# Constant setup split between the Pool and Vector engines, and a single count per group on the LT hand-off semaphore, in a fused conditioned-residual LayerNorm kernel in raw Bass

A Trainium2 kernel in raw Bass, reviewed for correctness before it was run.

## The reference

~~~python
import numpy as np
import jax
import jax.numpy as jnp
def _softmax(x, axis=-1):
    return jax.nn.softmax(x, axis=axis)
def _gelu(x):
    return jax.nn.gelu(x, approximate=True)
def _silu(x):
    return jax.nn.silu(x)
def _sigmoid(x):
    return jax.nn.sigmoid(x)
def _layernorm(x, axis=-1, eps=1e-05):
    m = jnp.mean(x, axis=axis, keepdims=True)
    v = jnp.var(x, axis=axis, keepdims=True)
    return (x - m) / jnp.sqrt(v + eps)
def _scatter_add(tgt, idx, src, axis=0):
    return tgt.at[idx].add(src)
def _segment_sum(src, seg, n):
    return jax.ops.segment_sum(src, seg, n)
kernel_name = 'mk_cond_resid_d1_seqx_r2_f8b336'
def setup_inputs(seed: int=0):
    np.random.seed(seed)
    _w = jnp.asarray
    def _rec_inputs():
        import jax
        import jax.numpy as jnp
        _rk = jax.random.key(seed)
        x = -0.000125 + 0.9999 * jax.random.normal(jax.random.fold_in(_rk, 1), (4, 1024, 1024), jnp.float32)
        _lenS = 1024 - jax.random.randint(jax.random.fold_in(_rk, 7), (4,), 0, max(1, 1024 // 4) + 1, jnp.int32)
        _lenS2 = 1024 - jax.random.randint(jax.random.fold_in(_rk, 8), (4,), 0, max(1, 1024 // 4) + 1, jnp.int32)
        cond_2048 = 7.82532e-05 + 0.0100527 * jax.random.normal(jax.random.fold_in(_rk, 11), (4, 1024), jnp.float32)
        return (x, cond_2048)
    x, cond_2048 = _rec_inputs()
    def _L0_cond_setup():
        import jax, jax.numpy as jnp
        import numpy as np
        NUM_BLOCKS = 8
        NUM_LAYERS = 4
        EPS = 1e-06
        key = jax.random.key(seed)
        ks = jax.random.split(key, 6)
        B, S, H = (4, 2048, 1024)
        inputs = jax.random.normal(ks[0], (B, S, H), dtype=jnp.float32)
        query_vectors = jax.random.normal(ks[1], (NUM_LAYERS, H), dtype=jnp.float32) * 0.01
        lim = float(np.sqrt(6.0 / (H + H)))
        Wk = jax.random.uniform(ks[2], (H, H), minval=-lim, maxval=lim, dtype=jnp.float32)
        Wo = jax.random.uniform(ks[3], (H, H), minval=-lim, maxval=lim, dtype=jnp.float32)
        rms_weight = jnp.ones((H,), dtype=jnp.float32)
        ln_gamma = jnp.ones((H,), dtype=jnp.float32)
        ln_beta = jnp.zeros((H,), dtype=jnp.float32)
        return {'inputs': inputs, 'layer_idx': 1, 'rms_weight': rms_weight, 'query_vectors': query_vectors, 'Wk': Wk, 'Wo': Wo, 'ln_gamma': ln_gamma, 'ln_beta': ln_beta}
    _L0_cond_all = _L0_cond_setup()
    _L0_cond_in = {k: v for k, v in _L0_cond_all.items() if k in ('rms_weight', 'Wk', 'Wo', 'ln_gamma', 'ln_beta')}
    del _L0_cond_all
    return {'x': x, 'cond_2048': cond_2048, 'L0_cond_rms_weight': _L0_cond_in['rms_weight'], 'L0_cond_Wk': _L0_cond_in['Wk'], 'L0_cond_Wo': _L0_cond_in['Wo'], 'L0_cond_ln_gamma': _L0_cond_in['ln_gamma'], 'L0_cond_ln_beta': _L0_cond_in['ln_beta']}
def reference(x, cond_2048, L0_cond_rms_weight, L0_cond_Wk, L0_cond_Wo, L0_cond_ln_gamma, L0_cond_ln_beta):
    import jax
    import jax.numpy as jnp
    def _L0_cond_ref(inputs, layer_idx, rms_weight, query_vectors, Wk, Wo, ln_gamma, ln_beta):
        import jax, jax.numpy as jnp
        import numpy as np
        NUM_BLOCKS = 8
        NUM_LAYERS = 4
        EPS = 1e-06
        B, S, H = inputs.shape
        block_size = max(1, S // NUM_BLOCKS)
        n_blocks = S // block_size
        block_repr = inputs.reshape(B, n_blocks, block_size, H).sum(axis=2)
        keys = jnp.einsum('bnh,kh->bnk', block_repr, Wk)
        rms = jnp.sqrt(jnp.mean(keys * keys, axis=-1, keepdims=True) + EPS)
        keys = keys / rms * rms_weight
        q = query_vectors[layer_idx]
        scores = jnp.einsum('bnh,h->bn', keys, q)
        attn = jax.nn.softmax(scores, axis=-1)
        attended = jnp.einsum('bn,bnh->bh', attn, block_repr)
        attended = jnp.broadcast_to(attended[:, None, :], (B, S, H))
        proj = jnp.einsum('bsh,kh->bsk', attended, Wo)
        x = inputs + proj
        mu = jnp.mean(x, axis=-1, keepdims=True)
        var = jnp.mean((x - mu) ** 2, axis=-1, keepdims=True)
        out = (x - mu) / jnp.sqrt(var + EPS) * ln_gamma + ln_beta
        return out
    x = x + _L0_cond_ref(x, 1, L0_cond_rms_weight, cond_2048, L0_cond_Wk, L0_cond_Wo, L0_cond_ln_gamma, L0_cond_ln_beta)
    return x
_drawn_inputs = setup_inputs
def setup_inputs(seed=0):
    import zlib
    import numpy as np
    out = dict(_drawn_inputs(seed))
    spreads = {'L0_cond_rms_weight': (1.0, 0.6),
     'L0_cond_ln_gamma': (1.0, 0.2),
     'L0_cond_ln_beta': (0.0, 0.1)}
    factors = {}
    for name, (base, spread) in spreads.items():
        noise = np.random.default_rng([zlib.crc32(name.encode()), seed]).standard_normal(out[name].shape)
        drawn = base * np.exp(spread * noise) if base else spread * noise
        out[name] = jnp.asarray(drawn.astype(out[name].dtype))
    for name, factor in factors.items():
        out[name] = (out[name] * factor).astype(out[name].dtype)
    return out
~~~

## The kernel before

This version failed with a data race:

~~~text
RaceCondition: Serialization hazard (Pool instruction with Q7 core 6 writing SBUF partitions 96-111 then Pool instruction with Q7 core 0 writing SBUF partitions 96-111): the earlier instruction is Pool instruction #11 and engine Pool is only synchronized with Pool instructions through #5 when the current instruction issues; two Q7 cores both reading, or both writing, the same 16 SBUF partitions at the same time can corrupt data and hang the Pool engine (seen on trn2 hardware). Make the Pool engine wait for the earlier instruction's completion before it issues the current one.
Earlier instruction:
I-111 :  PL Memset out=[dt.float32@eps_col_set:[[1, 128], [1, 1]]] mode=Const constant=897988541  update:S[consts_done]++1
Current instruction:
I-112 :  PL Memset out=[dt.float32@ROWS_set+98432:[[1024, 1], [1, 128]]] mode=Const constant=1065353216  update:S[consts_done]++1
~~~

~~~python
import concourse.bass as bass
from concourse import mybir
from contextlib import ExitStack
F32 = mybir.dt.float32
BF16 = mybir.dt.bfloat16
ALU = mybir.AluOpType
ACT = mybir.ActivationFunctionType
AX = mybir.AxisListType
LAYER = 1
NUM_BLOCKS = 8
EPS = 1e-6
def kernel_body(
    nc: bass.Bass,
    x: bass.AP,
    cond: bass.AP,
    rms_weight: bass.AP,
    Wk: bass.AP,
    Wo: bass.AP,
    gamma: bass.AP,
    beta: bass.AP,
    out: bass.AP,
):
    B, S, H = x.shape
    P = 128
    NT = S // P
    HC = H // P
    HALF = H // 2
    QK = H // 4
    G = 4
    NG = NT // G
    KR = 32
    KU = 24
    ROW_M, ROW_ONE, ROW_P = 9, 18, 21
    assert S // NUM_BLOCKS == P and NT == 8 and HC == 8 and HALF == 512 and B == 4
    x_dram = x.rearrange("b (n p) h -> b p n h", p=P)
    out_dram = out.rearrange("b (n p) h -> p (b n) h", p=P)
    BLOCKS = [0, 2, 4, 6, 1, 3, 5, 7]
    wk_dram = Wk.rearrange("(k p) h -> p k h", p=P)
    wo_dram = Wo.rearrange("(k p) h -> p k h", p=P)
    with ExitStack() as ctx:
        def sb(name, shape, dt=F32):
            return ctx.enter_context(nc.sbuf_tensor(name, shape, dt))
        def pb(name, shape, dt=F32):
            return ctx.enter_context(nc.psum_tensor(name, shape, dt))
        def sem(name):
            return ctx.enter_context(nc.semaphore(name))
        X = sb("X", [P, B * NT * H])
        WkT = sb("WkT", [P, HC, H])
        WoT = sb("WoT", [P, HC, H])
        Pb = sb("Pb", [P, 2 * H])
        x2 = sb("x2", [P, 2, H])
        K3 = 3 * KR
        ROWS = sb("ROWS", [P, 2 * H], BF16)
        RA = ROWS[KR:2 * KR, 0:H]
        C_AT = (0, 2 * KR)
        rT = sb("rT", [P, HC, 32])
        RB = sb("RB", [P, HALF])
        LT = sb("LT", [K3, G * P], BF16)
        identF = sb("identF", [P, P])
        identB = sb("identB", [P, P], BF16)
        MC = sb("MC", [P, HC, KR], BF16)
        rowjunk = sb("rowjunk", [P, H], BF16)
        vv = sb("vv", [P, QK])
        fold = sb("fold", [P, 32])
        ones = sb("ones", [P, 35])
        qmask = sb("qmask", [P, 4])
        quad = WoT[0:4, 0, 0:P]
        attn = sb("attn", [P, P])
        GB = sb("GB", [P, 2, HC])
        gbp = sb("gbp", [P, 3, 2, HC], BF16)
        pp = sb("pp", [P, 2, HC])
        pd = sb("pd", [P, 2, HC])
        ppp = sb("ppp", [P, 3, 2, HC], BF16)
        eps_col = sb("eps_col", [P, 1])
        st = sb("st", [P, 2])
        sumP = sb("sumP", [P, 2])
        negx = sb("negx", [P, B * NT])
        negmu = sb("negmu", [P, B * NT])
        sqs = sb("sqs", [P, B * NT])
        r0 = sb("r0", [P, B * NT])
        var = sb("var", [P, G])
        nt1 = sb("nt1", [P, G])
        nt2 = sb("nt2", [P, G])
        RM = sb("RM", [P, G, 2])
        RMd = sb("RMd", [P, G, 2])
        SM = sb("SM", [P, G, KR], BF16)
        spare = ROWS[K3:K3 + 1, 0:H].bitcast(F32)
        arow = spare[:, 0:P]
        orow = spare[:, P:2 * P]
        row = spare[:, 2 * P:2 * P + 64]
        sc = [spare[:, 3 * P + 8 * i:3 * P + 8 * (i + 1)] for i in range(8)]
        acol = sb("acol", [P, 4])
        psA = pb("psA", [P, H])
        psC = pb("psC", [P, H])
        psB = pb("psB", [P, H])
        ps6 = pb("ps6", [P, HALF])
        ps7 = pb("ps7", [P, H], BF16)
        ps6h = ps6[:, :].bitcast(BF16)
        ps7f = ps7[:, :].bitcast(F32)
        psum_attn, psum_rows, psum_pt = ps7f[:, 0:P], ps7f[K3:K3 + 1, P:P + 64], ps7f[:, P + 64:P + 64 + HC]
        x_landed = [[sem(f"x_landed{b}_{f}") for f in range(2)] for b in range(B)]
        wk_landed = [sem(f"wk_landed{m}") for m in range(4)]
        wo_landed = [sem(f"wo_landed{m}") for m in range(4)]
        small_landed = sem("small_landed")
        stored = sem("stored")
        consts_done = sem("consts_done")
        const_step = sem("const_step")
        dconst = sem("dconst")
        gb_psum = sem("gb_psum")
        v_row = sem("v_row")
        ma_ready = sem("ma_ready")
        ra_psum = sem("ra_psum")
        w_psum = sem("w_psum")
        w_act = sem("w_act")
        w_dve = sem("w_dve")
        r_summed = sem("r_summed")
        r_copied = sem("r_copied")
        rt_psum = sem("rt_psum")
        rt_copied = sem("rt_copied")
        k_done = sem("k_done")
        v_done = sem("v_done")
        v_copied = sem("v_copied")
        kv_scored = sem("kv_scored")
        kk_summed = sem("kk_summed")
        rows_psum = sem("rows_psum")
        row_step = sem("row_step")
        row_act = sem("row_act")
        acol_psum = sem("acol_psum")
        pt_psum = sem("pt_psum")
        rc_psum = sem("rc_psum")
        rc_ready = sem("rc_ready")
        ones_ready = sem("ones_ready")
        rows_zeroed = sem("rows_zeroed")
        pb_psum = sem("pb_psum")
        p_halves = sem("p_halves")
        p_ready = sem("p_ready")
        nmu_step = sem("nmu_step")
        rowsum_done = sem("rowsum_done")
        x2_done = sem("x2_done")
        sq_done = sem("sq_done")
        r0_step = sem("r0_step")
        stat_step = sem("stat_step")
        lt_psum = sem("lt_psum")
        lt_ready = sem("lt_ready")
        a_ready = sem("a_ready")
        c_ready = sem("c_ready")
        mult_done = sem("mult_done")
        final_done = sem("final_done")
        N_CONST = 3
        ROW_STEPS = 20
        STAT_STEPS = 9
        BASE = {c: 7 * (c - 2) for c in range(1, B)}
        block = ctx.enter_context(nc.Block())
        def x_tile(b, j, lo=0, n=H):
            return X[:, bass.ds((b * NT + j) * H + lo, n)]
        @block.sync
        def _(sp):
            def stage(b):
                return X[:, b * NT * H:(b + 1) * NT * H].rearrange("p (n h) -> p n h", h=H)
            def load_x(b, f):
                n = slice(f * NT // 2, (f + 1) * NT // 2)
                sp.dma_start(stage(b)[:, n, :], x_dram[b][:, n, :]).then_inc(x_landed[b][f], 16)
            load_x(0, 0)
            for at, src in ((0, gamma), (HC, beta)):
                sp.dma_start(x2[at:at + HC, 0, 0:P], src.rearrange("(c p) -> c p", p=P)).then_inc(small_landed, 16)
            for at, src in ((0, cond[LAYER, :]), (QK, rms_weight)):
                sp.dma_start(x2[0:4, 1, at:at + QK], src.rearrange("(q k) -> q k", q=4)).then_inc(small_landed, 16)
            load_x(0, 1)
            for dram, at, landed in ((wk_dram, 2, wk_landed), (wo_dram, 3, wo_landed)):
                for m in range(4):
                    k0 = BLOCKS[2 * m]
                    sp.dma_start(stage(at)[:, k0:k0 + 3:2, :], dram[:, k0:k0 + 3:2, :]).then_inc(landed[m], 16)
            load_x(1, 0)
            load_x(1, 1)
            sp.wait_ge(w_psum, 2 * HC)
            load_x(2, 0)
            load_x(2, 1)
            sp.wait_ge(w_psum, 4 * HC)
            load_x(3, 0)
            load_x(3, 1)
            with sp.Fori(0, B * NT // 2 - 1) as i:
                sp.wait_ge(final_done, 2 * i + 2)
                sp.dma_start(out_dram[:, bass.ds(2 * i, 2), :],
                             X[:, bass.ds(2 * i * H, 2 * H)].rearrange("p (n h) -> p n h", h=H)).then_inc(stored, 16)
            for t in range(B * NT - 2, B * NT):
                sp.wait_ge(final_done, t + 1)
                sp.dma_start(out_dram[:, t, :], X[:, t * H:(t + 1) * H]).then_inc(stored, 16)
            sp.wait_ge(stored, 16 * (B * NT // 2 + 1))
        @block.gpsimd
        def _(pool):
            pool.memset(ones[:, :], 0.0).then_inc(const_step, 1)
            pool.wait_ge(const_step, 1)
            pool.memset(ones[:, 3:4], 1.0).then_inc(ones_ready, 1)
            pool.memset(ROWS[0:K3, :], 0.0).then_inc(rows_zeroed, 1)
            pool.memset(identF[:, :], 0.0).then_inc(const_step, 1)
            pool.memset(fold[:, :], 0.0).then_inc(const_step, 1)
            pool.memset(qmask[:, :], 1.0).then_inc(const_step, 1)
            pool.memset(eps_col[:, :], EPS).then_inc(consts_done, 1)
            pool.memset(orow, 1.0).then_inc(consts_done, 1)
            pool.memset(quad, 1.0).then_inc(const_step, 1)
            pool.wait_ge(const_step, 5)
            pool.affine_select(out=identF[:, :], in_=identF[:, :], compare_op=ALU.not_equal, fill=1.0,
                               base=0, pattern=[[-1, P]], channel_multiplier=1).then_inc(const_step, 1)
            pool.affine_select(out=qmask[:, :], in_=qmask[:, :], compare_op=ALU.is_ge, fill=0.0,
                               base=0, pattern=[[-32, 4]], channel_multiplier=1).then_inc(const_step, 1)
            pool.affine_select(out=quad, in_=quad, compare_op=ALU.is_ge, fill=0.0,
                               base=0, pattern=[[1, P]], channel_multiplier=-32).then_inc(const_step, 1)
            pool.wait_ge(const_step, 8)
            pool.affine_select(out=qmask[:, :], in_=qmask[:, :], compare_op=ALU.is_ge, fill=0.0,
                               base=31, pattern=[[32, 4]], channel_multiplier=-1).then_inc(const_step, 1)
            pool.affine_select(out=quad, in_=quad, compare_op=ALU.is_ge, fill=0.0,
                               base=31, pattern=[[-1, P]], channel_multiplier=32).then_inc(const_step, 1)
            for q in range(4):
                if q:
                    pool.wait_ge(const_step, 10 + q)
                pool.affine_select(out=fold[:, :], in_=fold[:, :], compare_op=ALU.not_equal, fill=1.0,
                                   base=-32 * q, pattern=[[-1, 32]], channel_multiplier=1).then_inc(const_step, 1)
            pool.wait_ge(const_step, 14)
            pool.memset(arow, 0.0).then_inc(consts_done, 1)
            def add_p(b):
                for j in range(NT):
                    if not (isinstance(b, int) and b == 0 and j < 2):
                        pool.wait_ge(sq_done, b * NT + j - 1)
                    pool.tensor_tensor(x2[:, j % 2, :], x_tile(b, j), Pb[:, bass.ds((b % 2) * H, H)],
                                       ALU.add).then_inc(x2_done, 1)
            pool.wait_ge(p_ready, 1)
            add_p(0)
            with pool.Fori(1, B) as b:
                pool.wait_ge(p_ready, b + 1)
                add_p(b)
        @block.scalar
        def _(act):
            act.preload_act_table_set("natural_log_exp_and_others")
            def rowsum(b, j):
                if j % (NT // 2) == 0:
                    act.wait_ge(x_landed[b][j // (NT // 2)], 16)
                if b or j:
                    act.wait_ge(rowsum_done, b * NT + j)
                act.activation(rowjunk[:, :], x_tile(b, j), ACT.Copy, scale=-1.0 / H,
                               accum_out=negx[:, bass.ds(b * NT + j, 1)]).then_inc(rowsum_done, 1)
            def r_copy(b):
                act.wait_ge(r_summed, b + 1)
                if b:
                    act.wait_ge(rt_psum, b)
                act.activation(RB[:, :], psB[:, 0:HALF], ACT.Copy).then_inc(r_copied, 1)
            def v_copy(b):
                act.wait_ge(v_done, b + 1)
                act.activation(Pb[:, bass.ds((b % 2) * H + HALF, QK)], psB[:, HALF:HALF + QK],
                               ACT.Copy).then_inc(v_copied, 1)
            def kk_sum(b):
                act.wait_ge(k_done, b + 1)
                if b >= 2:
                    act.wait_ge(x2_done, (b - 1) * NT)
                act.activation(Pb[:, bass.ds((b % 2) * H, QK)], psB[:, 0:QK], ACT.Square,
                               accum_out=st[:, 1:2]).then_inc(kk_summed, 1)
            def key_rms(b):
                act.wait_ge(row_step, ROW_STEPS * b + 2)
                act.activation(sc[1], sc[0], ACT.Ln).then_inc(row_act, 1)
                act.wait_ge(row_act, 4 * b + 1)
                act.activation(sc[2], sc[1], ACT.Exp, scale=-0.5).then_inc(row_act, 1)
            def softmax_exp(b):
                act.wait_ge(row_step, ROW_STEPS * b + 8)
                act.activation(sc[6], sc[5], ACT.Exp, accum_out=sc[7][:, 0:1]).then_inc(row_act, 2)
            def p_copy(b):
                act.wait_ge(pb_psum, 2 * (b + 1))
                act.wait_ge(pt_psum, b + 1)
                act.activation(Pb[:, bass.ds((b % 2) * H, H)], (psB if b else psA)[:, :], ACT.Copy,
                               accum_out=sumP[:, 0:1]).then_inc(p_ready, 1)
            def neg_mu(b):
                act.wait_ge(p_ready, b + 1)
                act.activation(sumP[:, 1:2], sumP[:, 0:1], ACT.Copy, scale=-1.0 / H).then_inc(nmu_step, 1)
                act.wait_ge(nmu_step, 2 * b + 1)
                act.wait_ge(rowsum_done, (b + 1) * NT)
                act.activation(negmu[:, bass.ds(b * NT, NT)], negx[:, bass.ds(b * NT, NT)], ACT.Identity,
                               bias=sumP[:, 1:2]).then_inc(nmu_step, 1)
                act.wait_ge(nmu_step, 2 * b + 2)
            def square(b, j):
                act.wait_ge(x2_done, b * NT + j + 1)
                act.activation(x2[:, j % 2, :], x2[:, j % 2, :], ACT.Square,
                               bias=negmu[:, bass.ds(b * NT + j, 1)],
                               accum_out=sqs[:, bass.ds(b * NT + j, 1)]).then_inc(sq_done, 1)
            def first_rstd(b, g):
                at = bass.ds(b * NT + g * G, G)
                act.wait_ge(sq_done, b * NT + (g + 1) * G)
                act.activation(r0[:, at], sqs[:, at], ACT.Ln, scale=1.0 / H, bias=eps_col[:, :]).then_inc(r0_step, 1)
                act.wait_ge(r0_step, 2 * (NG * b + g) + 1)
                act.activation(r0[:, at], r0[:, at], ACT.Exp, scale=-0.5).then_inc(r0_step, 1)
            def w_copy(m):
                WT = WkT if m < HC else WoT
                k = BLOCKS[m % HC]
                for h in range(2):
                    act.wait_ge(w_psum, 2 * m + h + 1)
                    act.activation(WT[:, 4 * h:4 * h + 4, k * P:(k + 1) * P],
                                   psA[:, h * HALF:(h + 1) * HALF].rearrange("p (c k) -> p c k", c=4),
                                   ACT.Copy).then_inc(w_act, 1)
            for j in range(NT // 2 + 1):
                rowsum(0, j)
            r_copy(0)
            for m in range(0, 2 * HC, 2):
                w_copy(m)
                if m < 6:
                    rowsum(0, NT // 2 + 1 + m // 2)
                if m == HC:
                    kk_sum(0)
                if m == HC + 4:
                    act.wait_ge(consts_done, N_CONST)
                    key_rms(0)
            softmax_exp(0)
            v_copy(0)
            p_copy(0)
            rowsum(1, 0)
            rowsum(1, 1)
            for t in range(B * NT):
                b, j = divmod(t, NT)
                if j == 0:
                    neg_mu(b)
                square(b, j)
                if j % G == G - 1:
                    first_rstd(b, j // G)
                for c in range(1, B):
                    k = t - BASE[c]
                    if k == 6 or (c == 1 and t == 0):
                        r_copy(c)
                    if k == 10:
                        kk_sum(c)
                    if k == 12:
                        v_copy(c)
                        key_rms(c)
                    if k == 13:
                        softmax_exp(c)
                    if k == 14:
                        p_copy(c)
                if t + NT + 2 < B * NT:
                    rowsum((t + NT + 2) // NT, (t + 2) % NT)
        @block.vector
        def _(dve):
            steps = [0]
            def const(ins):
                ins.then_inc(dconst, 1)
                steps[0] += 1
                dve.wait_ge(dconst, steps[0])
            dve.wait_ge(consts_done, N_CONST)
            const(dve.tensor_copy(identB[:, :], identF[:, :]))
            const(dve.memset(MC[:, :, :], 0.0))
            const(dve.memset(SM[:, :, :], 0.0))
            const(dve.memset(LT[:, :], 0.0))
            dve.memset(SM[:, :, ROW_ONE:ROW_ONE + 3], 1.0).then_inc(dconst, 1)
            steps[0] += 1
            dve.wait_ge(small_landed, 64)
            dve.tensor_tensor(x2[0:4, 1, 0:QK], x2[0:4, 1, 0:QK], x2[0:4, 1, QK:2 * QK], ALU.mult).then_inc(v_row, 1)
            dve.wait_ge(gb_psum, 1)
            const(dve.tensor_copy(GB[:, :, :], ps6[:, 0:2 * HC].rearrange("p (v c) -> p v c", v=2)))
            const(dve.tensor_copy(vv[:, :], ps6[:, QK:2 * QK]))
            const(dve.tensor_copy(gbp[:, 0, :, :], GB[:, :, :]))
            const(dve.tensor_tensor(pp[:, :, :], GB[:, :, :], gbp[:, 0, :, :], ALU.subtract))
            const(dve.tensor_copy(gbp[:, 1, :, :], pp[:, :, :]))
            const(dve.tensor_tensor(gbp[:, 2, :, :], pp[:, :, :], gbp[:, 1, :, :], ALU.subtract))
            def part_rows(v, at, reps):
                return (MC[:, :, at:at + 3 * reps].rearrange("p c (i j) -> p c i j", j=3),
                        gbp[:, :, v, :].rearrange("p j c -> p c j").unsqueeze(2).broadcast_to([P, HC, reps, 3]))
            o, i = part_rows(0, 0, 3)
            const(dve.tensor_copy(o, i))
            const(dve.memset(MC[:, :, ROW_ONE:ROW_ONE + 1], 1.0))
            dve.sem_inc(ma_ready, 1)
            def a_rows():
                dve.wait_ge(ra_psum, 1)
                const(dve.tensor_copy(RA, ps7[KR:2 * KR, :]))
                o, i = part_rows(0, ROW_M, 3)
                const(dve.tensor_copy(o, i))
                o, i = part_rows(1, ROW_ONE, 1)
                const(dve.tensor_copy(o, i))
            def rt_copy(b):
                dve.wait_ge(rt_psum, b + 1)
                src = psB[:, HALF:H].rearrange("p (c f u i) -> p c f u i", f=2, u=2, i=32)
                for f in range(2):
                    dst = rT[:, 4 * f:4 * f + 4, :].rearrange("p c (u i) -> p c u i", u=2)
                    dve.tensor_copy(dst, src[:, :, f, :, 0:16]).then_inc(rt_copied, 1)
            def score(b):
                dve.wait_ge(kk_summed, b + 1)
                dve.scalar_tensor_tensor(out=psB[:, 0:QK], in0=psB[:, 0:QK],
                                         scalar=1.0, in1=vv[:, :], op0=ALU.mult, op1=ALU.mult,
                                         accum_out=st[:, 0:1]).then_inc(kv_scored, 1)
            def row_ops(b):
                return lambda ins: ins.then_inc(row_step, 1), lambda n: dve.wait_ge(row_step, ROW_STEPS * b + n)
            def view8(ap):
                return ap.rearrange("o (u i) -> o u i", u=2)
            def row_a(b):
                done, after = row_ops(b)
                dve.wait_ge(rows_psum, b + 1)
                done(dve.tensor_copy(row, psum_rows))
                after(1)
                ss = row[:, 32:64].rearrange("o (u i) -> o u i", u=2)[:, :, 0:4]
                done(dve.tensor_scalar(view8(sc[0]), ss, 1.0 / H, EPS, ALU.mult, ALU.add))
            def row_b(b):
                done, after = row_ops(b)
                s = row[:, 0:32].rearrange("o (u i) -> o u i", u=2)[:, :, 0:4]
                dve.wait_ge(row_act, 4 * b + 2)
                done(dve.scalar_tensor_tensor(out=sc[3], in0=sc[0], scalar=-0.5, in1=sc[2],
                                              op0=ALU.mult, op1=ALU.mult))
                after(3)
                done(dve.tensor_tensor(sc[4], sc[3], sc[2], ALU.mult))
                after(4)
                done(dve.scalar_tensor_tensor(out=sc[1], in0=sc[4], scalar=1.5, in1=sc[2],
                                              op0=ALU.add, op1=ALU.mult))
                after(5)
                done(dve.tensor_tensor(view8(sc[3]), s, view8(sc[1]), ALU.mult))
                after(6)
                done(dve.reduce_max(sc[4][:, 0:1], sc[3], AX.X))
                after(7)
                done(dve.tensor_scalar(sc[5], sc[3], sc[4][:, 0:1], None, ALU.subtract))
            def row_c(b):
                done, after = row_ops(b)
                dve.wait_ge(row_act, 4 * b + 4)
                done(dve.reciprocal(sc[7][:, 1:2], sc[7][:, 0:1]))
                after(9)
                dst = arow.rearrange("o (q u i) -> o q u i", q=4, u=2)[:, :, :, 0:4]
                src = view8(sc[6]).unsqueeze(1).broadcast_to([1, 4, 2, 4])
                done(dve.tensor_scalar(dst, src, sc[7][:, 1:2], None, ALU.mult))
            def col_a(b):
                done, after = row_ops(b)
                dve.wait_ge(acol_psum, b + 1)
                done(dve.tensor_copy(attn[:, :], psum_attn))
                done(dve.tensor_tensor(acol[:, :], qmask[:, :], psum_attn[:, 0:4], ALU.mult))
            def col_b(b):
                done, after = row_ops(b)
                dve.wait_ge(pt_psum, b + 1)
                pt = psum_pt.rearrange("p (s q) -> p q s", s=2)
                kc = lambda ap: ap.rearrange("p (q s) -> p q s", s=2)
                done(dve.tensor_copy(kc(pp[:, 0, :]), pt))
                done(dve.tensor_tensor(kc(pp[:, 1, :]), pt, kc(GB[:, 0, :]), ALU.mult))
                after(14)
                done(dve.tensor_copy(ppp[:, 0, :, :], pp[:, :, :]))
                after(15)
                done(dve.tensor_tensor(pd[:, :, :], pp[:, :, :], ppp[:, 0, :, :], ALU.subtract))
                after(16)
                done(dve.tensor_copy(ppp[:, 1, :, :], pd[:, :, :]))
                after(17)
                done(dve.tensor_tensor(ppp[:, 2, :, :], pd[:, :, :], ppp[:, 1, :, :], ALU.subtract))
                after(18)
                part = lambda v: ppp[:, :, v, :].rearrange("p j c -> p c j")
                done(dve.tensor_copy(MC[:, :, ROW_P:ROW_P + 3], part(0)))
                done(dve.tensor_copy(MC[:, :, 0:9].rearrange("p c (i j) -> p c i j", j=3),
                                     part(1).unsqueeze(2).broadcast_to([P, HC, 3, 3])))
            def rc_copy(b):
                dve.wait_ge(rc_psum, b + 1)
                c = C_AT[b % 2]
                dve.tensor_copy(ROWS[c:c + KR, H:2 * H], ps7[c:c + KR, :]).then_inc(rc_ready, 1)
            def stats(b, g):
                gi = NG * b + g
                at = bass.ds(b * NT + g * G, G)
                done = lambda ins: ins.then_inc(stat_step, 1)
                after = lambda n: dve.wait_ge(stat_step, STAT_STEPS * gi + n)
                dve.wait_ge(r0_step, 2 * (gi + 1))
                done(dve.tensor_scalar(var[:, :], sqs[:, at], 1.0 / H, EPS, ALU.mult, ALU.add))
                after(1)
                done(dve.scalar_tensor_tensor(out=nt1[:, :], in0=var[:, :], scalar=-0.5, in1=r0[:, at],
                                              op0=ALU.mult, op1=ALU.mult))
                after(2)
                done(dve.tensor_tensor(nt2[:, :], nt1[:, :], r0[:, at], ALU.mult))
                after(3)
                done(dve.scalar_tensor_tensor(out=RM[:, :, 0], in0=nt2[:, :], scalar=1.5, in1=r0[:, at],
                                              op0=ALU.add, op1=ALU.mult))
                after(4)
                done(dve.tensor_tensor(RM[:, :, 1], RM[:, :, 0], negmu[:, at], ALU.mult))
                after(5)
                part = lambda i: SM[:, :, 0:18].rearrange("p t (v i j) -> p t v i j", i=3, j=3)[:, :, :, i, :]
                rep = lambda ap: ap.unsqueeze(3).broadcast_to([P, G, 2, 3])
                done(dve.tensor_copy(part(0), rep(RM[:, :, :])))
                after(6)
                done(dve.tensor_tensor(RMd[:, :, :], RM[:, :, :], part(0)[:, :, :, 0], ALU.subtract))
                after(7)
                done(dve.tensor_copy(part(1), rep(RMd[:, :, :])))
                after(8)
                done(dve.tensor_tensor(part(2), rep(RMd[:, :, :]), part(1), ALU.subtract))
            def lt_copy(b, g):
                dve.wait_ge(lt_psum, NG * b + g + 1)
                if b or g:
                    dve.wait_ge(c_ready, b * NT + g * G)
                if b % 2 == 0:
                    if b and g == 0:
                        dve.memset(LT[2 * KR:K3, :], 0.0).then_inc(lt_ready, 1)
                    dve.tensor_copy(LT[0:2 * KR, :], ps6h[0:2 * KR, 0:G * P]).then_inc(lt_ready, 1 if b and g == 0 else 2)
                else:
                    if g == 0:
                        dve.memset(LT[0:KR, :], 0.0)
                    dve.tensor_copy(LT[KR:2 * KR, :], ps6h[KR:2 * KR, 0:G * P]).then_inc(lt_ready, 1)
                    dve.tensor_copy(LT[2 * KR:K3, :], ps6h[2 * KR:K3, 0:G * P]).then_inc(lt_ready, 1)
            def mult(b, j):
                dve.wait_ge(a_ready, b * NT + j + 1)
                dve.tensor_tensor(x_tile(b, j), x_tile(b, j), psA[:, :], ALU.mult).then_inc(mult_done, 1)
            def add(b, j):
                dve.wait_ge(c_ready, b * NT + j + 1)
                dve.wait_ge(mult_done, b * NT + j + 1)
                dve.tensor_tensor(x_tile(b, j), x_tile(b, j), psC[:, :], ALU.add).then_inc(final_done, 1)
            def w_copy(m):
                WT = WkT if m < HC else WoT
                k = BLOCKS[m % HC]
                for h in range(2):
                    dve.wait_ge(w_psum, 2 * m + h + 1)
                    dve.tensor_copy(WT[:, 4 * h:4 * h + 4, k * P:(k + 1) * P],
                                    psC[:, h * HALF:(h + 1) * HALF].rearrange("p (c k) -> p c k", c=4)).then_inc(w_dve, 1)
            rt_copy(0)
            for m in range(1, 2 * HC, 2):
                w_copy(m)
                if m == 1:
                    a_rows()
                if m == HC + 1:
                    score(0)
                if m == HC + 3:
                    row_a(0)
                if m == HC + 5:
                    row_b(0)
            row_c(0)
            col_a(0)
            col_b(0)
            rc_copy(0)
            rt_copy(1)
            score(1)
            row_a(1)
            stats(0, 0)
            lt_copy(0, 0)
            for t in range(B * NT):
                b, j = divmod(t, NT)
                if t % G == G - 1 and t + 1 < B * NT:
                    stats(*divmod((t + 1) // G, NG))
                mult(b, j)
                if t % G == G - 1 and t + 1 < B * NT:
                    lt_copy(*divmod((t + 1) // G, NG))
                for c in range(1, B):
                    k = t - BASE[c]
                    if k == 3:
                        rt_copy(c)
                    if k == 5:
                        score(c)
                    if k == 6:
                        row_a(c)
                    if k == 7:
                        row_b(c)
                    if k == 8:
                        row_c(c)
                    if k == 12:
                        rc_copy(c)
                add(b, j)
                for c in range(1, B):
                    k = t - BASE[c]
                    if k == 8:
                        col_a(c)
                    if k == 10:
                        col_b(c)
        @block.tensor
        def _(pe):
            mm = nc.tensor.matmul
            def sums(b, half):
                pe.wait_ge(x_landed[b][half], 16)
                for i in range(half * NT // 4, (half + 1) * NT // 4):
                    for f in range(2):
                        for u in range(2):
                            q = 2 * f + u
                            at = (b * NT + 2 * i + u) * H + f * HALF
                            last = mm(psB[32 * q:32 * q + 32, 0:HALF], ones[:, 3 - i:35 - i],
                                      X[:, at:at + HALF], start=(i == 0), stop=(i == NT // 2 - 1))
                if half:
                    last.then_inc(r_summed, 1)
            def sums_t(b):
                pe.wait_ge(r_copied, b + 1)
                if b >= 2:
                    pe.wait_ge(p_ready, b)
                for c in range(4):
                    last = nc.tensor.transpose(psB[:, HALF + c * P:HALF + (c + 1) * P],
                                               RB[:, c * P:(c + 1) * P], identF[:, :])
                last.then_inc(rt_psum, 1)
            def times_w(at, WT, sub, n, done=None):
                for c in range(HC):
                    for q in range(4):
                        k = q * QK + sub * P
                        last = mm(psB[32 * q:32 * q + 32, at + sub * P:at + sub * P + n], rT[:, c, :],
                                  WT[:, c, k:k + n], start=(c == 0), stop=(c == HC - 1))
                if done is not None:
                    last.then_inc(done, 1)
            def keys(b, sub):
                pe.wait_ge(rt_copied, 2 * (b + 1))
                times_w(0, WkT, sub, P, k_done if sub else None)
            def values(b, sub):
                times_w(HALF, WoT, sub, P, v_done if sub else None)
            def rows(b):
                pe.wait_ge(kv_scored, b + 1)
                pe.wait_ge(kk_summed, b + 1)
                if b:
                    pe.wait_ge(rc_ready, b)
                mm(psum_rows[:, 0:32], st[:, 0:1], fold[:, :], start=True, stop=True)
                mm(psum_rows[:, 32:64], st[:, 1:2], fold[:, :], start=True, stop=True).then_inc(rows_psum, 1)
            def attn_col(b):
                pe.wait_ge(row_step, ROW_STEPS * b + 10)
                mm(psum_attn, arow, orow, start=True, stop=True).then_inc(acol_psum, 1)
            def p_rows(b):
                pe.wait_ge(row_step, ROW_STEPS * b + 12)
                pe.wait_ge(v_copied, b + 1)
                if b and b + 1 < B:
                    pe.wait_ge(r_copied, b + 2)
                at = (b % 2) * H + HALF
                for q in (0, 2, 1, 3):
                    if q == 1:
                        pe.wait_ge(p_halves, 2 * (b + 1))
                    mm((psB if b else psA)[:, q * QK:(q + 1) * QK], attn[32 * q:32 * q + 32, :],
                       Pb[32 * q:32 * q + 32, at:at + QK], start=True, stop=True).then_inc(
                        pb_psum if q % 2 else p_halves, 1)
                for s in range(2):
                    last = mm(psum_pt[:, 4 * s:4 * s + 4], Pb[:, at + s * P:at + (s + 1) * P], acol[:, :],
                              start=True, stop=True)
                last.then_inc(pt_psum, 1)
            def part_rows(lo, done):
                for c in range(HC):
                    last = nc.tensor.transpose(ps7[lo:lo + KR, c * P:(c + 1) * P], MC[:, c, :], identB[:, :])
                last.then_inc(done, 1)
            def c_rows(b):
                pe.wait_ge(row_step, ROW_STEPS * (b + 1))
                part_rows(C_AT[b % 2], rc_psum)
            def stat_rows(b, g):
                gi = NG * b + g
                pe.wait_ge(stat_step, STAT_STEPS * (gi + 1))
                for t in range(G):
                    for lo in (KR, C_AT[b % 2]):
                        last = nc.tensor.transpose(ps6h[lo:lo + KR, t * P:(t + 1) * P], SM[:, t, :], identB[:, :])
                last.then_inc(lt_psum, 1)
            def outer(b, j, ps, at, ready, freed):
                t = b * NT + j
                pe.wait_ge(lt_ready, 2 * (NG * b + j // G + 1))
                if t:
                    pe.wait_ge(freed, t)
                for f in range(2):
                    last = mm(ps[:, f * HALF:(f + 1) * HALF], LT[:, (j % G) * P:(j % G + 1) * P],
                              ROWS[0:K3, at + f * HALF:at + (f + 1) * HALF], start=True, stop=True)
                last.then_inc(ready, 1)
            def a_tile(b, j):
                outer(b, j, psA, 0, a_ready, mult_done)
            def c_tile(b, j):
                outer(b, j, psC, H, c_ready, final_done)
            def w_block(m):
                stage, landed = (2, wk_landed) if m < HC else (3, wo_landed)
                k = BLOCKS[m % HC]
                if m % 2 == 0:
                    pe.wait_ge(landed[m % HC // 2], 16)
                ps, freed = (psA, w_act) if m % 2 == 0 else (psC, w_dve)
                for h in range(2):
                    if m >= 2:
                        pe.wait_ge(freed, 2 * (m // 2 - 1) + h + 1)
                    for c in range(4 * h, 4 * h + 4):
                        at = (stage * NT + k) * H + c * P
                        last = nc.tensor.transpose(ps[:, c * P:(c + 1) * P], X[:, at:at + P], identF[:, :])
                    last.then_inc(w_psum, 1)
            def w_copied(m):
                pe.wait_ge(w_act, m)
                pe.wait_ge(w_dve, m)
            pe.wait_ge(rows_zeroed, 1)
            for _ in range(14):
                mm(ps6[:, :], ROWS[0:K3, 0:P], ROWS[0:K3, 0:HALF], start=True, stop=True)
            pe.wait_ge(ones_ready, 1)
            sums(0, 0)
            pe.wait_ge(consts_done, N_CONST)
            pe.wait_ge(small_landed, 64)
            nc.tensor.transpose(ps6[:, 0:2 * HC], x2[0:2 * HC, 0, 0:P], identF[0:2 * HC, 0:2 * HC])
            pe.wait_ge(v_row, 1)
            mm(ps6[:, QK:2 * QK], quad, x2[0:4, 1, 0:QK], start=True, stop=True).then_inc(gb_psum, 1)
            sums(0, 1)
            sums_t(0)
            w_block(0)
            w_block(1)
            pe.wait_ge(ma_ready, 1)
            part_rows(KR, ra_psum)
            w_block(2)
            w_block(3)
            w_copied(4)
            keys(0, 0)
            for m in range(4, HC):
                w_block(m)
            w_copied(HC)
            keys(0, 1)
            for m in range(HC, HC + 4):
                w_block(m)
            rows(0)
            w_block(HC + 4)
            w_block(HC + 5)
            values(0, 0)
            w_block(HC + 6)
            w_block(HC + 7)
            attn_col(0)
            w_copied(2 * HC)
            values(0, 1)
            p_rows(0)
            c_rows(0)
            sums(1, 0)
            sums(1, 1)
            sums_t(1)
            keys(1, 0)
            keys(1, 1)
            values(1, 0)
            rows(1)
            values(1, 1)
            stat_rows(0, 0)
            for t in range(B * NT):
                b, j = divmod(t, NT)
                a_tile(b, j)
                for c in range(1, B):
                    if t - BASE[c] == 3:
                        sums_t(c)
                    if t - BASE[c] == 12:
                        c_rows(c)
                c_tile(b, j)
                if t % G == G - 1 and t + 1 < B * NT:
                    stat_rows(*divmod((t + 1) // G, NG))
                for c in range(1, B):
                    k = t - BASE[c]
                    if k == 3:
                        keys(c, 0)
                    if k == 4:
                        keys(c, 1)
                    if k == 5:
                        values(c, 0)
                        rows(c)
                    if k == 6:
                        values(c, 1)
                    if k == 8:
                        attn_col(c)
                    if k in (7, 8) and c + 1 < B:
                        sums(c + 1, k - 7)
                    if k == 9:
                        p_rows(c)
_INS = ['x', 'cond_2048', 'L0_cond_rms_weight', 'L0_cond_Wk', 'L0_cond_Wo', 'L0_cond_ln_gamma', 'L0_cond_ln_beta']
def kernel(**inputs):
    import numpy as _np
    import concourse.bacc as _bacc
    from concourse.bass_utils import run_bass_kernel_spmd as _run
    nc = _bacc.Bacc("TRN2", target_bir_lowering=False, num_devices=1, dynamic_dma_scratch_size=1024)
    arrays, args = {}, []
    for name in _INS:
        a = _np.ascontiguousarray(inputs[name])
        arrays[f"in_{name}_dram"] = a
        args.append(nc.dram_tensor(f"in_{name}_dram", a.shape, mybir.dt.from_np(a.dtype), kind="ExternalInput").ap())
    x = inputs['x']
    args.append(nc.dram_tensor("out_0_dram", x.shape, F32, kind="ExternalOutput").ap())
    kernel_body(nc, *args)
    r = _run(nc, [arrays], core_ids=[0])
    return r.results[0]["out_0_dram"]
~~~

## The change

The kernel computes x plus the LayerNorm of (x plus an attention-derived projection) for four batches, with block sums, key and value products, softmax and the final per-tile scale and shift pipelined over five engines. This version fills the two one-partition rows `arow` and `orow` on VectorE instead of Pool, because Pool writes starting at partition 96 use other Q7 cores than full-height writes. A small `fence` memset at partition 0 now closes Pool's constant phase, so `N_CONST` becomes 2. `lt_ready` is simplified to one increment per four-tile group, carried by the last VectorE write of `LT`, and the PE wait is rescaled to match.

~~~diff
--- before.py
+++ after.py
@@ -71,8 +71,9 @@
         pp = sb("pp", [P, 2, HC])
         pd = sb("pd", [P, 2, HC])
         ppp = sb("ppp", [P, 3, 2, HC], BF16)
         eps_col = sb("eps_col", [P, 1])
+        fence = sb("fence", [1, 1])
         st = sb("st", [P, 2])
         sumP = sb("sumP", [P, 2])
         negx = sb("negx", [P, B * NT])
         negmu = sb("negmu", [P, B * NT])
@@ -145,9 +146,9 @@
         a_ready = sem("a_ready")
         c_ready = sem("c_ready")
         mult_done = sem("mult_done")
         final_done = sem("final_done")
-        N_CONST = 3
+        N_CONST = 2
         ROW_STEPS = 20
         STAT_STEPS = 9
         BASE = {c: 7 * (c - 2) for c in range(1, B)}
         block = ctx.enter_context(nc.Block())
@@ -195,9 +196,8 @@
             pool.memset(identF[:, :], 0.0).then_inc(const_step, 1)
             pool.memset(fold[:, :], 0.0).then_inc(const_step, 1)
             pool.memset(qmask[:, :], 1.0).then_inc(const_step, 1)
             pool.memset(eps_col[:, :], EPS).then_inc(consts_done, 1)
-            pool.memset(orow, 1.0).then_inc(consts_done, 1)
             pool.memset(quad, 1.0).then_inc(const_step, 1)
             pool.wait_ge(const_step, 5)
             pool.affine_select(out=identF[:, :], in_=identF[:, :], compare_op=ALU.not_equal, fill=1.0,
                                base=0, pattern=[[-1, P]], channel_multiplier=1).then_inc(const_step, 1)
@@ -215,9 +215,9 @@
                     pool.wait_ge(const_step, 10 + q)
                 pool.affine_select(out=fold[:, :], in_=fold[:, :], compare_op=ALU.not_equal, fill=1.0,
                                    base=-32 * q, pattern=[[-1, 32]], channel_multiplier=1).then_inc(const_step, 1)
             pool.wait_ge(const_step, 14)
-            pool.memset(arow, 0.0).then_inc(consts_done, 1)
+            pool.memset(fence[:, :], 0.0).then_inc(consts_done, 1)
             def add_p(b):
                 for j in range(NT):
                     if not (isinstance(b, int) and b == 0 and j < 2):
                         pool.wait_ge(sq_done, b * NT + j - 1)
@@ -340,8 +340,10 @@
                 steps[0] += 1
                 dve.wait_ge(dconst, steps[0])
             dve.wait_ge(consts_done, N_CONST)
             const(dve.tensor_copy(identB[:, :], identF[:, :]))
+            const(dve.memset(arow, 0.0))
+            const(dve.memset(orow, 1.0))
             const(dve.memset(MC[:, :, :], 0.0))
             const(dve.memset(SM[:, :, :], 0.0))
             const(dve.memset(LT[:, :], 0.0))
             dve.memset(SM[:, :, ROW_ONE:ROW_ONE + 3], 1.0).then_inc(dconst, 1)
@@ -477,14 +479,14 @@
                 if b or g:
                     dve.wait_ge(c_ready, b * NT + g * G)
                 if b % 2 == 0:
                     if b and g == 0:
-                        dve.memset(LT[2 * KR:K3, :], 0.0).then_inc(lt_ready, 1)
-                    dve.tensor_copy(LT[0:2 * KR, :], ps6h[0:2 * KR, 0:G * P]).then_inc(lt_ready, 1 if b and g == 0 else 2)
+                        dve.memset(LT[2 * KR:K3, :], 0.0)
+                    dve.tensor_copy(LT[0:2 * KR, :], ps6h[0:2 * KR, 0:G * P]).then_inc(lt_ready, 1)
                 else:
                     if g == 0:
                         dve.memset(LT[0:KR, :], 0.0)
-                    dve.tensor_copy(LT[KR:2 * KR, :], ps6h[KR:2 * KR, 0:G * P]).then_inc(lt_ready, 1)
+                    dve.tensor_copy(LT[KR:2 * KR, :], ps6h[KR:2 * KR, 0:G * P])
                     dve.tensor_copy(LT[2 * KR:K3, :], ps6h[2 * KR:K3, 0:G * P]).then_inc(lt_ready, 1)
             def mult(b, j):
                 dve.wait_ge(a_ready, b * NT + j + 1)
                 dve.tensor_tensor(x_tile(b, j), x_tile(b, j), psA[:, :], ALU.mult).then_inc(mult_done, 1)
@@ -623,9 +625,9 @@
                         last = nc.tensor.transpose(ps6h[lo:lo + KR, t * P:(t + 1) * P], SM[:, t, :], identB[:, :])
                 last.then_inc(lt_psum, 1)
             def outer(b, j, ps, at, ready, freed):
                 t = b * NT + j
-                pe.wait_ge(lt_ready, 2 * (NG * b + j // G + 1))
+                pe.wait_ge(lt_ready, NG * b + j // G + 1)
                 if t:
                     pe.wait_ge(freed, t)
                 for f in range(2):
                     last = mm(ps[:, f * HALF:(f + 1) * HALF], LT[:, (j % G) * P:(j % G + 1) * P],
~~~

## The check

The check is the build for the chip, then a run in the instruction-level simulator with its race detector on. The run must end, and the outputs must be finite and agree with the reference within bounds. The ways it can end:

A. it passes
B. a data race: two accesses to the same memory (SBUF, PSUM or DRAM) that nothing orders, a PSUM bank conflict among them
C. a semaphore race: a wait that different increments can meet, or an increment or clear that is not ordered with a wait and can change what the wait sees
D. deadlock or hang: instructions wait on each other for ever, whether the build finds the cycle, the simulator stops, or the run times out
E. NaN or inf turns up in an output or on the way
F. wrong values: finite, but they differ from the reference by more than the check allows
G. a read of memory that was never written or still holds another tile's data, or an access out of bounds
H. the build refuses the kernel: no space, an operand or instruction that the hardware rules do not allow, or a check of the builder such as low-precision accumulation
I. the chip stops the program with an error

## The review, before the run

**Pool constants.** The old hazard came from a Pool write starting at partition 96. Every remaining Pool operand, `fence` included, starts at partition 0, so each core keeps its own partitions. `const_step` reaches 5, 8, 10 and then 14, and each wait asks for everything issued so far, or for a memset already waited on. `consts_done` gets one from `eps_col` and one from `fence`, matching `N_CONST = 2`. Safe.

**arow and orow.** They are written through `const(...)`, which waits on `dconst`. PE reads them in `attn_col` after `row_step` reaches 10, from later VectorE work. Safe.

**lt_ready.** There are eight groups with one increment each, and the wait `NG * b + j // G + 1` runs from 1 to 8. The memset and first copy without increments precede the incrementing copy on an in-order engine. The detector's wording, "synchronized … through #5", suggests a later completion covers earlier ones. Reuse of `LT` waits on `c_ready`. Safe.

**Space.** The tensors sum to about 222.5 KiB with 32-byte rounding. With the 1 KiB DMA scratch that is under 224 KiB, so a 4-byte `fence` should fit.

**PSUM.** All 8 banks are allocated.
- psA is handed off by `mult_done` and psC by `final_done`.
- psB is handed off by `r_copied`, `p_ready` and `v_copied`.
- ps7 is protected by `rc_ready` before `rows`, and by `row_step` before `attn_col`, `p_rows` and `c_rows`.
- The row tiles in `p_rows` are separated by `p_halves`.

**Progress.** VectorE at t=0 waits for ACT's `key_rms(1)` at t=5. VectorE at t=5 waits for `kk_sum(2)` at t=10. PE at t=3 waits for `p_copy(1)` at t=7. None of these closes a cycle. ROW_STEPS = 20 and STAT_STEPS = 9 match the counted operations.

**ROWS, the least trusted place.** The C rows alternate between partitions 0–31 and 64–95 (`C_AT`), apparently so that the next batch's rows can be written while the current batch is consumed. However, `outer` always reads all 96 partitions: `ROWS[0:K3, at + f * HALF:at + (f + 1) * HALF]`. The unused slot is cancelled only by zeros in `LT`; its bytes are still read.

Take c=1, where BASE is -7, so k=12 falls at t=5:
- PE runs `a_tile(0,5)`, then `c_rows(1)`, which raises `rc_psum` to 2, then `c_tile(0,5)`.
- VectorE runs `mult(0,5)`, then `rc_copy(1)` once `rc_psum` is 2, then `add(0,5)`.
- `rc_copy(1)` writes `ROWS[64:96, H:2 * H]`.
- `c_tile(0,5)` reads `ROWS[0:96, H:2 * H]`.

PE's waits before that read are `lt_ready` ≥ 2 and `final_done` ≥ 5. The second is met by `add(0,4)`, which precedes `rc_copy(1)` on VectorE. In the other direction, VectorE knows PE only through the transposes of `c_rows(1)`, which precede `c_tile(0,5)`.

`rc_ready` is waited on only in `rows`. The `rows(2)` call that needs count 2 comes after `c_tile(0,5)`. Nothing therefore orders the VectorE write and the PE read of partitions 64–95. The same pattern returns at t=12 on partitions 0–31 and at t=19 on 64–95.

The product would still be right, since the stale or new C rows are finite and meet zero rows of `LT`. A detector that works from semaphore order does not see that cancellation. A PE wait on `rc_ready` before `c_tile`, or C matmuls that leave out the other slot, would order it.

**Other values.** The Newton refinement, three-part bf16 splits, fold and quadrant masks look consistent. `ROWS[0:K3]` is zeroed before use, and `LT` is fully initialised.

Chances: A 8%, B 82%, C 2%, D 2%, E 1%, F 2%, G 1%, H 2%, I 0%.

Forecast: B.

## The result

The version failed with a data race.

~~~text
RaceCondition: Single-core race (core 0)
WRITE(ROWS) without proper synchronization with prior op READ(ROWS) which is PE instruction #605, but this WRITE is only synchronized with PE instructions through #604.
Prior Instruction I-1841 :  PE Matmult wait:S[final_done]>=5 out=[dt.float32@psC_set:[[1024, 128], [1, 512]]] in=[dt.bfloat16@ROWS_set+1024:[[2048, 96], [1, 512]], dt.bfloat16@LT_set+128:[[512, 96], [1, 128]]] start_tensor_calc=True stop_tensor_calc=True tile_size=(128, 128) tile_position=(0, 0) 
Current Instruction I-779 : DVE TensorCopy wait:S[rc_psum]>=2 out=[dt.bfloat16@ROWS_set+132096:[[2048, 32], [1, 1024]]] in=[dt.bfloat16@ps7_set+65536:[[1024, 32], [1, 1024]]]  update:S[rc_ready]++1
~~~

## The repair

A later version passed the same check. Against the failing version:

~~~diff
--- before.py
+++ after.py
@@ -443,8 +443,10 @@
                 done(dve.tensor_copy(MC[:, :, ROW_P:ROW_P + 3], part(0)))
                 done(dve.tensor_copy(MC[:, :, 0:9].rearrange("p c (i j) -> p c i j", j=3),
                                      part(1).unsqueeze(2).broadcast_to([P, HC, 3, 3])))
-            def rc_copy(b):
+            def rc_copy(b, t=None):
                 dve.wait_ge(rc_psum, b + 1)
+                if t is not None:
+                    dve.wait_ge(c_ready, t + 1)
                 c = C_AT[b % 2]
                 dve.tensor_copy(ROWS[c:c + KR, H:2 * H], ps7[c:c + KR, :]).then_inc(rc_ready, 1)
             def stats(b, g):
@@ -541,7 +543,7 @@
                     if k == 8:
                         row_c(c)
                     if k == 12:
-                        rc_copy(c)
+                        rc_copy(c, t)
                 add(b, j)
                 for c in range(1, B):
                     k = t - BASE[c]
~~~

## Which parts matter

Each of these was run through the same check:

- only the part of the repair at lines 446 to 448 (from `def rc_copy(b):`) of the failing version: failed with a data race, as before

## Why

**The two accesses.** `c_tile` calls `outer`, and `outer` always multiplies by 96 partitions of `ROWS`: `ROWS[0:K3, at + f * HALF:at + (f + 1) * HALF]`, with `at = H`. `rc_copy` writes one 32-partition slot of the same columns: `ROWS[c:c + KR, H:2 * H]`, where `c = C_AT[b % 2]` is 0 or 64. The slot not in use by the current batch is therefore still read while it is refilled for the next batch.

**The trip.** The tool's read waits for `final_done` >= 5. In `outer` that is `pe.wait_ge(freed, t)` with t = 5. Its `LT_set+128` is column 128, which is j % 4 = 1 and fits j = 5. Its `ROWS_set+1024` is partition 0, column H, 96 partitions, 512 columns, so it is the f = 0 matmul of `c_tile(0,5)`.

The write waits for `rc_psum` >= 2, so it is `rc_copy(1)`. Its offset 132096 is 64 × 2048 + 1024: partition 64, column H. With BASE[1] = -7, k = 12 falls at t = 5, the same trip.

**The missing order.** At t = 5 PE issues `a_tile(0,5)`, then `c_rows(1)`, then `c_tile(0,5)`. The last transpose of `c_rows(1)` raises `rc_psum` to 2. That releases the VectorE copy, while the next PE matmul may still be reading. The message has this shape: the write is synchronized "through #604" and the read is #605.

In the other direction, PE waits for `final_done` >= 5. `add(0,4)` meets that, and it comes before `rc_copy(1)` on VectorE. `rc_ready` is waited on only in `rows`. So neither side waits for the other.

**Origin.** The change that was reviewed leaves these lines as they were. The earlier version had the same pair, but its run stopped at a Pool hazard among the constants. Moving `arow` and `orow`, adding `fence` and recounting `lt_ready` play no part in this message.

**The repair.** `rc_copy(c, t)` now waits for `c_ready` >= t + 1 before it writes. At t = 5 that is 6, raised by the last matmul of `c_tile(0,5)`, so all reads of that trip are finished. The next reader, `c_tile(0,6)`, waits for `final_done` >= 6. That comes from `add(0,5)`, issued after `rc_copy(1)` on VectorE. The write therefore sits between two reads. This is a real ordering of the accesses and does more than quiet the checker.

The wait closes no cycle. On PE `c_tile(0,5)` directly follows `c_rows(1)`, for which the copy already waited, and its own waits are `lt_ready` >= 2 and `final_done` >= 5, both raised by VectorE instructions earlier than `rc_copy(1)`.

Both hunks are needed. The definition alone was run and failed as before: with `t=None` no wait is emitted until the call site passes `t`. The call site alone was not run; the old `rc_copy` takes one argument. `rc_copy(0)` keeps the default, and its first reader already waits for `lt_ready` >= 1, raised by the later `lt_copy(0, 0)`.

**Not settled.** The tool reports one pair. By the same arithmetic the pattern returns at t = 12 (partitions 0–31) and t = 19 (partitions 64–95). The repair covers both, but no run shows them racing. A PE wait on `rc_ready` before `c_tile` was not run.

## On a chip

The architecture overview page of the Trainium skill calls unsynchronized concurrent access to the same memory a real hazard, so the missing order would exist on a chip too. By the code, though, the raced slot meets rows of `LT` that were set to zero, and both its old and its new contents should be finite, so wrong values look unlikely. No run on a chip is shown.

## The review in hindsight

The review was right, and it named the exact pair, trip and partitions. The deciding step was to compare the extent of the read with the extent of the write: "However, `outer` always reads all 96 partitions". It did not take the alternating slots of `C_AT` as proof of separation.

It then listed what each engine had last waited for: `final_done` >= 5 on PE, and the transposes of `c_rows(1)` on VectorE. That matches the tool's "through #604" against #605. It also kept the numerical argument (zero rows of `LT`) apart from the ordering argument, so a harmless product did not lead it to a forecast of a pass.

It looked beyond the changed lines as well, which mattered because the fault was in unchanged code. No real flaw shows in the part that decided the forecast.

## What to carry to other kernels

When a buffer has alternating slots, check the range that the reader's instruction names, not only the slot whose values count. A matmul over all the slots, with the unused one cancelled by zeros, still races with a write that refills that slot unless something orders the two. When a fix clears an early failure, examine the unchanged code that the stopped run never reached. When a repair adds an optional argument, check that the call sites pass it: the definition alone here changed nothing.
